# A change to a kernel

A Trainium2 kernel in raw Bass. Each change is traced through the code before it is run; then its result is given, and at the end why.

## The inputs

From the reference program:

~~~python
kernel_name = 'mk_conv_seq_d2_conv_nchw64_r4_22c021'
~~~

The reference program's inputs, by name, type and shape:

~~~text
x: float32 [8, 16, 64, 64]
L0_conv_ln_w: float32 [16]
L0_conv_ln_b: float32 [16]
L0_conv_dw_w: float32 [16, 1, 3, 3]
L0_conv_dw_b: float32 [16]
L0_conv_eca_w1: float32 [1, 1, 3]
L0_conv_eca_w2: float32 [1, 1, 3]
L0_conv_eca_w3: float32 [1, 1, 3]
L0_conv_eca_wc: float32 [1, 3, 3]
L0_conv_wq: float32 [16, 16]
L0_conv_wk: float32 [16, 16]
L0_conv_wv: float32 [16, 16]
L0_conv_down_w: float32 [8, 1, 2, 2]
L0_conv_down_b: float32 [8]
L0_conv_sa_w: float32 [1, 16]
L0_conv_sa_b: float32 [1]
L0_conv_po_w: float32 [16, 16]
L0_conv_po_b: float32 [16]
L1_conv_w_off: float32 [27, 16, 3, 3]
L1_conv_b_off: float32 [27]
L1_conv_w: float32 [16, 16, 3, 3]
L1_conv_b: float32 [16]
L1_conv_gamma: float32 [16]
L1_conv_beta: float32 [16]
~~~

## The kernel

This version passes the check below. Parts that the changes do not touch are left out, as marked.

~~~python
from contextlib import ExitStack
import numpy as np
import concourse.bass as bass
from concourse import mybir
F32 = mybir.dt.float32
BF16 = mybir.dt.bfloat16
ALU = mybir.AluOpType
ACT = mybir.ActivationFunctionType
AX = mybir.AxisListType
B, C, H, W = 8, 16, 64, 64
HW = H * W
P = B * C
# ... lines 13 to 17 left out
HE = H + SHIFT
K1 = WS * WS
K2 = (WS // 2) ** 2
CH = 512
NCH = HW // CH
RPC = CH // W
KK = 9
OC = 3 * KK
PAIRS = B // 2
BR = 4
NR = 2 * BR + 1
TOP = BR + 1
# ... lines 30 to 42 stand in the diff
    for name, n in spec:
        out[name] = (at, at + n)
        at += n
    return out, at
WCOL, NWC = _columns(_WCOLS)
RCOL, NRC = _columns(_RCOLS)
CCOL, NCC = _columns(_CCOLS)
def constants():
    c = np.zeros((P, NCC), np.float32)
    def put(name, a):
        c[:a.shape[0], CCOL[name][0]:CCOL[name][1]] = a.reshape(a.shape[0], -1)
    p = np.arange(P)
    bm = (p[:, None] // C == np.arange(B)).astype(np.float32)
    put("ident", np.eye(P, dtype=np.float32))
    put("bmask", bm)
    put("h0", bm * (p[:, None] % C < CS))
    put("h1", bm * (p[:, None] % C >= CS))
    put("ec", (p[:, None] % C == np.arange(C)).astype(np.float32))
# ... lines 61 to 68 stand in the diff
    put("xg", isx[:, None] * (np.arange(CH) % W)[None].astype(np.float32))
    put("jrel", np.tile(np.arange(NR) - float(BR), (P, 1)))
# ... lines 71 to 84 stand in the diff
        def sb(name, shape, dt=F32):
# ... lines 86 to 92 stand in the diff
        cst = sb("cst", [P, NCC])
        bcol = sb("bcol", [PAIRS * OC, 1])
        xp = sb("xp", [P, (H + 2) * (W + 2)])
# ... lines 96 to 102 stand in the diff
        flag = sb("flag", [1, 1], mybir.dt.int32)
        def cutter(name, n):
            region, at = sb(name, [P, n]), [0]
            def cut(k):
                if k is None:
                    at[0] = 0
                    return None
                at[0] += k
                assert at[0] <= n, (name, at[0], n)
                return region[:, at[0] - k:at[0]]
            return cut
        cut = cutter("region", 27680)
        xe = cut(HE * HE)
        qw = cut(HW)
        kw = cut(HW)
        vw = cut(HW)
        kv = cut(NWR * NWR * 2 * K2)
        x1 = cut(HW)
        ye = cut(HE * HE)
# ... lines 122 to 129 stand in the diff
        kb = cut2(2 * 2 * B * K1).rearrange("p (u w k) -> p u w k", u=2, w=2)
        kvb = cut2(2 * 2 * 2 * B * K2).rearrange("p (u w t k) -> p u w t k", u=2, w=2, t=2)
        ee = cut2(2 * B * (K1 + K2)).rearrange("p (u k) -> p u k", u=2)
        pts = cut2(2 * 5 * P).rearrange("p (u t k) -> p u t k", u=2, t=5)
        v0 = cut2(2 * 2 * P).rearrange("p (u w a b c) -> p u w a b c", u=2, w=2, a=4, b=2)
        v1 = cut2(2 * 2 * P).rearrange("p (u w k) -> p u w k", u=2, w=2)
        qs = cut2(2 * 2 * K1).rearrange("p (u w k) -> p u w k", u=2, w=2)
        vs = cut2(2 * 2 * 2 * K1).rearrange("p (u w d k) -> p u w d k", u=2, w=2, d=2)
        on = cut2(2 * P).rearrange("p (u k) -> p u k", u=2)
# ... lines 139 to 147 stand in the diff
        PS = ctx.enter_context(nc.psum_tensor("PS", [P, 8, 512], F32))
        def w_(name):
            return wr[:, WCOL[name][0]:WCOL[name][1]]
        def r_(name):
            return rp[:, RCOL[name][0]:RCOL[name][1]]
        def c_(name, parts=P):
            return cst[0:parts, CCOL[name][0]:CCOL[name][1]]
# ... lines 155 to 157 left out
        xe3, ye3, x13, xp3 = grid(xe, HE), grid(ye, HE), grid(x1, W), grid(xp[:, :], W + 2)
        x03 = grid(x0, W)
        img4 = img.rearrange("p (r k o) -> p r k o", k=KK, o=C)
        os4 = osam.rearrange("p (r g o) -> p r g o", g=PAIRS, o=C)
        aw4 = aw.rearrange("p (r k j) -> p r k j", k=KK, j=NR)
        mk4 = mk.rearrange("p (r g k) -> p r g k", g=PAIRS, k=KK)
        py4 = py.rearrange("p (r g k) -> p r g k", g=PAIRS, k=KK)
        kv4 = kv.rearrange("p (w t k) -> p w t k", t=2, k=K2)
        def mid(ap, n):
            return ap.unsqueeze(1).to_broadcast([ap.shape[0], n, ap.shape[1]])
        def end(ap, n):
            return ap.unsqueeze(len(ap.shape)).to_broadcast(list(ap.shape) + [n])
        def done(n, per=1):
            return (n + 3) * per
        def free(n, per=1):
            return (n + 1) * per
        x_in, w_in = sem("x_in"), sem("w_in")
        bd_ready, pads_ready = sem("bd_ready"), sem("pads_ready")
# ... lines 176 to 179 left out
        down_step, conv_step, eca_step = sem("down_step"), sem("conv_step"), sem("eca_step")
        eca_sum, eca_pre, eca_gate, eca_back = sem("eca_sum"), sem("eca_pre"), sem("eca_gate"), sem("eca_back")
        staged, s_ready, vt_ready, max_ready = sem("staged"), sem("s_ready"), sem("vt_ready"), sem("max_ready")
        sub_ready, exp_ready, sum_ready, rcp_ready = sem("sub_ready"), sem("exp_ready"), sem("sum_ready"), sem("rcp_ready")
        vt_out, pt_ready, pt_out, o_ready = sem("vt_out"), sem("pt_ready"), sem("pt_out"), sem("o_ready")
        on_ready, ot_ready, ye_out, yext_ready = sem("on_ready"), sem("ot_ready"), sem("ye_out"), sem("yext_ready")
# ... lines 186 to 196 stand in the diff
        u_ready, os_ready = sem("u_ready"), sem("os_ready")
        off_max, off_row, off_step, flag_ready = sem("off_max"), sem("off_row"), sem("off_step"), sem("flag_ready")
        abs_ready, part_ready = sem("abs_ready"), sem("part_ready")
# ... lines 200 to 217 stand in the diff
        def _(sp):
            sp.dma_start(x0, x.rearrange("b c h w -> (b c) (h w)")).then_inc(x_in, 16)
            for b in range(B):
                sp.dma_start(wr[C * b:C * (b + 1), :], wpack).then_inc(w_in, 16)
            sp.dma_start(rp[:, :], rpack.to_broadcast([P, NRC])).then_inc(w_in, 16)
# ... lines 223 to 248 stand in the diff
                             z[:, bass.ds(n * 1024, 1024)]).then_inc(stored, 16)
            sp.wait_ge(stored, 64)
        @block.gpsimd
        def _(pool):
            pool.memset(v0, 0.0).then_inc(pads_ready, 1)
            pool.memset(xp[:, :], 0.0).then_inc(pads_ready, 1)
# ... lines 255 to 263 left out
            with pool.Fori(0, 32 // 2) as step:
                i = step * 2
                for u in range(2):
# ... lines 267 to 271 left out
                    pool.tensor_tensor(
                        kb[:, u].rearrange("p w (b k) -> p w b k", b=B),
                        kw[:, bass.ds(n * 2 * K1, 2 * K1)].rearrange("p (w k) -> p w k", w=2).unsqueeze(2).to_broadcast([P, 2, B, K1]),
                        mid(c_("h0"), 2).unsqueeze(3).to_broadcast([P, 2, B, K1]), ALU.mult).then_inc(staged, 1)
                    pool.tensor_tensor(
                        kvb[:, u].rearrange("p w t (b k) -> p (w t) b k", b=B),
                        kv[:, bass.ds(n * 4 * K2, 4 * K2)].rearrange("p (w k) -> p w k", w=4).unsqueeze(2).to_broadcast([P, 4, B, K2]),
                        mid(c_("h1"), 4).unsqueeze(3).to_broadcast([P, 4, B, K2]), ALU.mult).then_inc(staged, 1)
            pool.wait_ge(ye_out, done(31))
# ... lines 281 to 352 stand in the diff
            v.tensor_scalar(bd[:, MEAN, :].rearrange("p (b c) -> p b c", b=B), end(bm, C), 1.0 / C, None, ALU.mult).then_inc(bd_ready, 1)
            for slot, name in ((WQ, "wq"), (WK, "wk"), (WV, "wv"), (PO, "po")):
                v.tensor_tensor(bd[:, slot, :].rearrange("p (b c) -> p b c", b=B), mid(w_(name), B), end(bm, C), ALU.mult).then_inc(bd_ready, 1)
            v.tensor_scalar(bd[:, SA, :].rearrange("p (b c) -> p b c", b=B), end(bm, C), w_("sa"), None, ALU.mult).then_inc(bd_ready, 1)
            for h in range(2):
                v.tensor_tensor(
                    woff[:, h].rearrange("p t (b k) -> p t b k", b=PAIRS),
# ... lines 360 to 366 stand in the diff
            with dve.Fori(0, NCH // 2) as step:
                i = step * 2
                for u in range(2):
                    n = i + u
                    rows = xe3[:, bass.ds(n * RPC, RPC), 0:W]
                    dve.wait_ge(mu_ready, done(n))
# ... lines 373 to 389 left out
            for tap in range(4):
                for t, src in enumerate((kw, vw)):
                    o = kv4[:, :, t, :].rearrange("p w (r s) -> p w r s", r=4)
                    s4 = src.rearrange("p (w r a s b) -> p a b w r s", r=4, a=2, s=4, b=2)[:, tap // 2, tap % 2]
                    if tap == 0:
                        ins = v.tensor_scalar(o, s4, w_("down")[:, 0:1], w_("down_b") if t == 0 else 0.0, ALU.mult, ALU.add)
                    else:
                        dve.wait_ge(down_step, 2 * tap - 1 + t)
                        ins = v.scalar_tensor_tensor(o, s4, w_("down")[:, tap:tap + 1], o, ALU.mult, ALU.add)
                    ins.then_inc(down_step, 1)
            taps = [(0, 0)] + [(dy, dx) for dy in (-1, 0, 1) for dx in (-1, 0, 1) if (dy, dx) != (0, 0)]
            for n, (dy, dx) in enumerate(taps):
                wcol = w_("dw")[:, 3 * (dy + 1) + dx + 1:3 * (dy + 1) + dx + 2]
                if n == 0:
                    ins = v.tensor_scalar(x13, xe3[:, 0:H, 0:W], wcol, w_("dw_b"), ALU.mult, ALU.add)
                else:
                    ra, rb, ca, cb = max(0, -dy), H - max(0, dy), max(0, -dx), W - max(0, dx)
                    dve.wait_ge(conv_step, n)
                    ins = v.scalar_tensor_tensor(x13[:, ra:rb, ca:cb], xe3[:, ra + dy:rb + dy, ca + dx:cb + dx], wcol,
# ... lines 409 to 418 left out
            for t in range(3):
                for j, d in enumerate((1, 2, 4)):
# ... lines 421 to 423 left out
                    if t == 0:
                        ins = v.tensor_scalar(zz, src, wc, None, ALU.mult)
# ... lines 426 to 494 left out
            with dve.Fori(0, NCH // 2) as step:
# ... lines 496 to 500 left out
                for u in range(2):
                    n = i + u
                    dve.wait_ge(po_ready, done(n))
                    v.scalar_tensor_tensor(xp3[:, bass.ds(n * RPC + 1, RPC), 1:1 + W], grid(PS[:, 2 + u, :], W), w_("po_b"),
                                           x03[:, bass.ds(n * RPC, RPC), :], ALU.add, ALU.add).then_inc(xl_ready, 1)
            with dve.Fori(0, NCH // 2) as step:
                i = step * 2
                for u in range(2):
# ... lines 509 to 524 stand in the diff
                    dve.wait_ge(aw_ready, p * NCH + NCH + LAST)
                    for r in range(RPC):
# ... lines 527 to 556 stand in the diff
                                ALU.add).then_inc(abs_ready, 1)
                with dve.Fori(0, PAIRS) as g:
                    with dve.Fori(0, NBLK) as band:
                        interpolate(g * NBLK + band, g, band)
                dve.wait_ge(os_ready, done(NBLK * PAIRS * H - 1))
            with dve.Fori(0, NCH // 2) as step:
# ... lines 563 to 577 left out
            with dve.Fori(0, 4) as n:
                dve.wait_ge(f_ready, n + 1)
                zc = z[:, bass.ds(n * 1024, 1024)]
                v.tensor_tensor(grid(zc, W), grid(zc, W), xp3[:, bass.ds(n * 16 + 1, 16), 1:1 + W], ALU.add).then_inc(r_ready, 1)
        @block.scalar
# ... lines 583 to 589 stand in the diff
                for u in range(2):
                    n = i + u
                    act.wait_ge(bd_ready, 11)
                    act.wait_ge(xc_ready, done(n))
                    act.wait_ge(var_ready, free(n))
# ... lines 595 to 647 left out
            with act.Fori(0, NCH // 2) as step:
                i = step * 2
                for u in range(2):
                    n = i + u
                    act.wait_ge(gate_ready, done(n))
                    act.wait_ge(tt_ready, free(n))
                    a.activation(two[:, u, CH:], PS[:, u, :], ACT.Sigmoid, bias=r_("sa_b")).then_inc(sg_ready, 1)
            with act.Fori(0, NCH // 2) as step:
# ... lines 656 to 661 stand in the diff
                                     PS[:, 4 + 2 * u + q, 0:4 * PAIRS * OC].rearrange("p (r g k) -> p r g k", r=4, k=OC)[:, :, :, 0:KK],
                                     ACT.Copy).then_inc(py_out, 1)
# ... lines 664 to 670 stand in the diff
                act.wait_ge(t_ready, free(n))
                act.wait_ge(ab_ready, done(n, 2))
# ... lines 673 to 702 stand in the diff
                    n = i + u
                    act.wait_ge(ot2_ready, done(n))
                    a.activation(z[:, bass.ds(n * CH, CH)], PS[:, u, :], ACT.Identity, bias=w_("b"),
                                 accum_out=small[:, bass.ds(n + 8, 1)]).then_inc(z_ready, 1)
            act.wait_ge(z_ready, done(NCH - 1))
# ... lines 708 to 716 left out
        def _(pe):
            def mm(o, l, r, start=True, stop=True):
                return nc.tensor.matmul(o, l, r, start=start, stop=stop)
# ... lines 720 to 750 left out
            def scores(n, u):
                pe.wait_ge(staged, done(n, 4))
                pe.wait_ge(sub_ready, 2 * n + 4)
                for w in range(2):
                    mm(PS[64 * w:64 * (w + 1), u, :], qs[:, u, w, :], kb[:, u, w, :])
                    ins = mm(PS[64 * w:64 * (w + 1), 2, 0:P], qs[:, u, w, :], kvb[:, u, w, 0, :])
# ... lines 757 to 762 left out
            def attend(n, u):
# ... lines 764 to 771 left out
                for w in range(2):
# ... lines 773 to 776 left out
                    ins = mm(PS[part, 3, P:2 * P], pts[:, u, 4, part], v1[:, u, w, :])
# ... lines 778 to 817 left out
            with pe.Fori(0, NCH // 2) as step:
                i = step * 2
                for u in range(2):
                    n = i + u
                    pe.wait_ge(om_out, free(n, 2))
                    for h in range(2):
                        for t in range(KK):
                            ins = mm(PS[0:PAIRS * OC, 2 * h + u, :], woff[:, h, t, :],
                                     xp3[:, bass.ds(n * RPC + t // 3, RPC), t % 3:t % 3 + W], start=t == 0, stop=t == KK - 1)
                        ins.then_inc(om_ready, 1)
                    pe.wait_ge(om_out, done(n, 2))
                    pe.wait_ge(py_out, free(n, 2))
                    pe.wait_ge(mk_out, free(n, 2))
                    for r in range(RPC):
                        for h in range(2):
# ... lines 833 to 843 stand in the diff
                pe.wait_ge(u_ready, free(n))
                for k in range(KK):
                    ins = mm(PS[:, 3 * u + k // 3, 144 * (k % 3):144 * (k % 3 + 1)], wt[:, u, k, :],
                             img4[:, bass.ds(y + k // 3 if band is None else band * NR + TOP, NR), k, :])
                ins.then_inc(t_ready, 1)
            pe.wait_ge(py_out, done(NCH - 1, 2))
# ... lines 850 to 868 stand in the diff
                    for r in range(RPC):
                        px(p * H + y0 + r + 1, y0 + r + 1)
                        taps(p * H + y0 + r, y0 + r, r % 2, band)
                for r in range(RPC):
                    y = H - RPC + r
# ... lines 874 to 880 stand in the diff
                    n = i + u
                    pe.wait_ge(ob_ready, done(n))
                    pe.wait_ge(z_ready, free(n))
                    for r in range(RPC):
                        for h in range(2):
                            ins = mm(PS[64 * h:64 * (h + 1), u, W * r:W * (r + 1)], two[:, u, 64 * r:64 * (r + 1)], ident[:, 64 * h:64 * (h + 1)])
# ... lines 887 to 891 left out
def kernel(**inputs):
# ... lines 893 to 906 left out
    rows = {"w1": a[L0 + "eca_w1"], "w2": a[L0 + "eca_w2"], "w3": a[L0 + "eca_w3"], "wc": a[L0 + "eca_wc"], "sa_b": a[L0 + "sa_b"]}
    consts, sel = constants()
# ... lines 909 to 921 left out
~~~

## The check

Each version is built for the chip and then run in the instruction-level simulator with its race detector on. The run must end, and the outputs must be finite and agree with the reference within bounds. A version can fail by a data race, a semaphore race, a deadlock, NaN or inf, wrong values, a read of memory that it has not written, or a refusal by the build. The simulator fills memory that was never written with NaN and refuses most reads of bytes that still belong to an earlier tile.

## Change 1, to the kernel above

~~~diff
--- before.py
+++ after.py
@@ -30,13 +30,14 @@
 NBLK = -(-H // NR)
 IR = TOP + NBLK * NR
 LN_EPS, BN_EPS = 1e-6, 1e-5
-SP3 = 32
+FOLD = 27
+AHEAD = NCH
 _WCOLS = [("wq", C), ("wk", C), ("wv", C), ("po", C), ("sa", 1), ("woff", KK * OC), ("w", KK * C),
           ("ln_w", 1), ("ln_b", 1), ("dw_b", 1), ("po_b", 1), ("dw", KK), ("down", 4), ("down_b", 1),
           ("b", 1), ("gamma", 1), ("beta", 1)]
 _RCOLS = [("w1", 3), ("w2", 3), ("w3", 3), ("wc", 9), ("sa_b", 1)]
 _CCOLS = [("ident", P), ("eps_ln", 1), ("eps_bn", 1), ("bmask", B), ("h0", B), ("h1", B), ("ec", C), ("bmt", P), ("osum", P),
-          ("negx", 1), ("m1", 1), ("m2", 1), ("kxadd", 1), ("xg", CH), ("jrel", NR),
+          ("negx", 1), ("kxadd", 1), ("xg", CH), ("jrel", NR),
           ("jabs", NBLK * NR), ("yabs", H * KK)]
 def _columns(spec):
     at, out = 0, {}
@@ -61,8 +62,6 @@
     put("bmt", bm.T)
     put("osum", (p[:, None] % C == p[None] % C).astype(np.float32))
     put("negx", -(p[:, None] % W).astype(np.float32))
-    put("m1", (p[:96, None] >= SP3).astype(np.float32))
-    put("m2", (p[:96, None] >= 2 * SP3).astype(np.float32))
     ch = np.arange(PAIRS * OC) % OC
     isx = (ch >= KK) & (ch < 2 * KK)
     put("kxadd", (isx * (ch % 3 - 1.0))[:, None].astype(np.float32))
@@ -71,14 +70,14 @@
     put("jabs", np.tile(np.arange(NBLK * NR) * 1.0, (P, 1)))
     y, k = np.meshgrid(np.arange(H), np.arange(KK), indexing="ij")
     put("yabs", np.tile((y + k // 3 - 1.0).reshape(1, -1), (P, 1)))
-    sel = np.zeros((96, KK, 2, W), np.float32)
+    sel = np.zeros((2, 3, KK, KK, 2, W), np.float32)
     for s in range(3):
         for h in range(2):
             for k in range(KK):
-                sel[s * SP3 + h * KK + k, k, h] = 1.0
+                sel[h, s, k, k, h] = 1.0
     put("eps_ln", np.full((P, 1), LN_EPS))
     put("eps_bn", np.full((P, 1), BN_EPS))
-    return c, sel.reshape(96, -1)
+    return c, sel.reshape(2 * 3 * KK, -1)
 def build(nc, x, wpack, rpack, boff, consts, selc, out):
     ctx = ExitStack()
     with ctx:
@@ -86,7 +85,7 @@
             return ctx.enter_context(nc.sbuf_tensor(name, shape, dt))
         def sem(name):
             return ctx.enter_context(nc.semaphore(name))
-        om_dram = nc.dram_tensor("om_scratch", (B * OC, HW), F32, kind="Internal").ap()
+        px_dram = nc.dram_tensor("px_scratch", (B, 3, KK, HW), BF16, kind="Internal").ap()
         x0t = sb("x0", [P, HW])
         wr = sb("wr", [P, NWC])
         rp = sb("rp", [P, NRC])
@@ -96,7 +95,7 @@
         bd = sb("bd", [P, 6, P])
         MEAN, WQ, WK, WV, PO, SA = range(6)
         woff = sb("woff", [P, 2, KK, PAIRS * OC])
-        selb = sb("selb", [96, KK, P], BF16)
+        selb = sb("selb", [2 * 3 * KK, KK, P], BF16)
         two = sb("two", [P, 2, 2 * CH])
         small = sb("small", [P, 64])
         ecab = sb("ecab", [B, 128])
@@ -122,8 +121,8 @@
         cut(None)
         img = cut(IR * KK * C)
         osam = cut(H * PAIRS * C)
-        st = cut(HW)
-        z = st
+        z = cut(HW)
+        sx = z[:, 0:HW // 2].bitcast(BF16)[0:2 * 3 * KK, :]
         aw = cut(H * KK * NR)
         mk = cut(H * PAIRS * KK)
         cut2 = cutter("region2", 7776)
@@ -139,9 +138,9 @@
         sm = cut2(2 * 3 * 2 * B).rearrange("p (u t k) -> p u t k", u=2, t=3)
         cut2(None)
         wt = cut2(2 * KK * P).rearrange("p (u k s) -> p u k s", u=2, k=KK)
-        uu = cut2(2 * KK * NR * C).rearrange("p (u a o) -> p u a o", u=2, o=C)
-        sx = cut2(HW // 2).bitcast(BF16)
-        tmpb = cut2(HW // 8).bitcast(BF16)
+        uu = cut2(4 * KK * NR * C).rearrange("p (u a o) -> p u a o", u=4, o=C)
+        spl = osam[:, 0:3 * 2 * CH].bitcast(BF16).rearrange("p (u s k) -> p u s k", u=2, s=3)
+        rest = osam[0:PAIRS * OC, 3 * 2 * CH:4 * 2 * CH]
         py = x0t[:, 0:H * PAIRS * KK]
         ab = x0t[:, H * PAIRS * KK:H * PAIRS * KK + 2 * KK * W].rearrange("p (u k) -> p u k", u=2)
         x0 = x0t[:, :]
@@ -186,11 +185,13 @@
         yc_ready, gate_ready, sg_ready, gx_ready = sem("yc_ready"), sem("gate_ready"), sem("sg_ready"), sem("gx_ready")
         tt_ready, po_ready, xl_ready = sem("tt_ready"), sem("po_ready"), sem("xl_ready")
         om_ready, om_out, tr_ready, py_out, mk_out = sem("om_ready"), sem("om_out"), sem("tr_ready"), sem("py_out"), sem("mk_out")
-        om_done = sem("om_done")
-        om_stored = [sem("om_stored0"), sem("om_stored1")]
+        hi_ready, rest_ready, mid_ready, lo_ready = sem("hi_ready"), sem("rest_ready"), sem("mid_ready"), sem("lo_ready")
+        px_done = sem("px_done")
+        px_stored = [sem("px_stored0"), sem("px_stored1")]
         zeros_ready = sem("zeros_ready")
         pool_turn = sem("pool_turn")
-        ox_in, ox_step, px_ready = sem("ox_in"), sem("ox_step"), sem("px_ready")
+        act_turn = sem("act_turn")
+        px_in, px_ready, row_out, fold_ready = sem("px_in"), sem("px_ready"), sem("row_out"), sem("fold_ready")
         is_ready, im_ready, im_out = sem("is_ready"), sem("im_ready"), sem("im_out")
         ad_ready, aa_ready, ar_ready, aw_ready = sem("ad_ready"), sem("aa_ready"), sem("ar_ready"), sem("aw_ready")
         bc_ready, ab_ready, wt_ready, t_ready = sem("bc_ready"), sem("ab_ready"), sem("wt_ready"), sem("t_ready")
@@ -200,18 +201,27 @@
         ob_ready, ot2_ready, z_ready, bn_step = sem("ob_ready"), sem("ot2_ready"), sem("z_ready"), sem("bn_step")
         bn_sum, bn_mean, bn_sq, bn_var, bn_std, bn_aff = [sem("bn_" + n) for n in "sum mean sq var std aff".split()]
         f_ready, r_ready, stored = sem("f_ready"), sem("r_ready"), sem("stored")
-        def branches(eng, passes):
+        def branches(eng, streams, passes):
             eng.wait_ge(flag_ready, 1)
             large = eng.value_load(flag[0:1, 0:1], min_val=0, max_val=1)
             with eng.If(large == 0):
-                with eng.Fori(0, PAIRS) as g:
-                    passes(g, g, None)
+                streams()
                 eng.nop()
             with eng.Else():
                 with eng.Fori(0, PAIRS) as g:
                     with eng.Fori(0, NBLK) as band:
                         passes(g * NBLK + band, g, band)
                 eng.nop()
+        def stream(eng, pair):
+            def chunks(f):
+                f(0, 0)
+                with eng.Fori(0, (NCH - 2) // 2) as i:
+                    f(2 * i + 1, 1)
+                    f(2 * i + 2, 0)
+                f(NCH - 1, 1)
+            with eng.Fori(0, PAIRS - 1) as g:
+                pair(g, False, chunks)
+            pair(PAIRS - 1, True, chunks)
         block = ctx.enter_context(nc.Block())
         LAST = 2
         @block.sync
@@ -223,26 +233,38 @@
             sp.dma_start(cst[:, :], consts).then_inc(w_in, 16)
             for b in range(PAIRS):
                 sp.dma_start(bcol[OC * b:OC * (b + 1), :], boff).then_inc(w_in, 16)
-            sp.dma_start(two[0:96, :, :].rearrange("p a b -> p (a b)")[:, 0:KK * P], selc).then_inc(w_in, 16)
-            sp.sem_inc(om_done, 2)
+            sp.dma_start(two[0:2 * 3 * KK, :, :].rearrange("p a b -> p (a b)")[:, 0:KK * P], selc).then_inc(w_in, 16)
+            sp.sem_inc(px_done, 2)
             with sp.Fori(0, NCH // 2) as step:
                 i = step * 2
                 for u in range(2):
                     n = i + u
-                    sp.wait_ge(om_out, done(n, 2))
-                    for h in range(2):
-                        sp.dma_start(om_dram[h * PAIRS * OC:(h + 1) * PAIRS * OC, bass.ds(n * CH, CH)],
-                                     two[0:PAIRS * OC, u, h * CH:(h + 1) * CH]).then_inc(om_stored[u], 16)
-                    sp.wait_ge(om_stored[u], 16 * i + 32)
-                    sp.sem_inc(om_done, 1)
-            sp.wait_ge(zeros_ready, 1)
-            def load_px(p, g, band):
-                sp.wait_ge(ox_step, 20 * p + 20)
-                for s in range(3):
-                    for h in range(2):
-                        sp.dma_start(st[SP3 * s + KK * h:SP3 * s + KK * (h + 1), :],
-                                     om_dram[bass.ds(g * OC + h * PAIRS * OC + KK, KK), :]).then_inc(ox_in, 16)
-            branches(sp, load_px)
+                    sp.wait_ge(lo_ready, done(n))
+                    for b in range(B):
+                        row, h = OC * (b % PAIRS) + KK, b // PAIRS
+                        sp.dma_start(px_dram[b, :, :, bass.ds(n * CH, CH)].rearrange("s k c -> k s c"),
+                                     spl[row:row + KK, u, :, h * CH:(h + 1) * CH]).then_inc(px_stored[u], 16)
+                    sp.wait_ge(px_stored[u], 16 * B * (step + 1))
+                    sp.sem_inc(px_done, 1)
+            def load_px(count, g, first, n):
+                for h in range(2):
+                    sp.dma_start(sx[3 * KK * h:3 * KK * (h + 1), bass.ds(first, n)],
+                                 px_dram[bass.ds(g + h * PAIRS, 1), :, :, bass.ds(first, n)].rearrange("b s k c -> (b s k) c")).then_inc(px_in, 16)
+                sp.wait_ge(px_in, 32 * count + 32)
+                sp.sem_inc(px_ready, 1)
+            def all_px():
+                with sp.Fori(0, NCH) as c:
+                    load_px(c, 0, c * CH, CH)
+                def next_px(g):
+                    with sp.Fori(0, NCH) as c:
+                        sp.wait_ge(bc_ready, done(g * H + c * RPC + RPC - 1))
+                        load_px((g + 1) * NCH + c, g + 1, c * CH, CH)
+                with sp.Fori(0, PAIRS - 1) as g:
+                    next_px(g)
+            def pass_px(p, g, band):
+                sp.wait_ge(bc_ready, p * H + LAST)
+                load_px(p, g, 0, HW)
+            branches(sp, all_px, pass_px)
             with sp.Fori(0, 4) as n:
                 sp.wait_ge(r_ready, n + 1)
                 sp.dma_start(out.rearrange("b c h w -> (b c) (h w)")[:, bass.ds(n * 1024, 1024)],
@@ -281,72 +303,97 @@
             pool.tensor_copy(ye3[:, 0:SHIFT, SHIFT:HE], ye3[:, H:HE, SHIFT:HE]).then_inc(yext_ready, 1)
             pool.wait_ge(yext_ready, 1)
             pool.tensor_copy(ye3[:, 0:H, 0:SHIFT], ye3[:, 0:H, W:HE]).then_inc(yext_ready, 1)
-            pool.wait_ge(xl_ready, done(NCH - 1))
-            pool.memset(st[0:96, :], 0.0).then_inc(zeros_ready, 1)
+            pool.sem_inc(rest_ready, 2)
+            with pool.Fori(0, NCH // 2) as step:
+                i = step * 2
+                for u in range(2):
+                    n = i + u
+                    pool.wait_ge(hi_ready, done(n))
+                    pool.wait_ge(lo_ready, n + 2)
+                    pool.sem_inc(pool_turn, 1)
+                    pool.tensor_tensor(rest, two[0:PAIRS * OC, u, :], spl[0:PAIRS * OC, u, 0, :], ALU.subtract).then_inc(rest_ready, 1)
             pool.memset(img, 0.0).then_inc(zeros_ready, 1)
             pool.memset(wt, 0.0).then_inc(zeros_ready, 1)
             pool.sem_inc(is_ready, 4)
             pool.sem_inc(ad_ready, 2)
             pool.sem_inc(aw_ready, 2)
-            pool.sem_inc(ox_step, 20)
-            pool.wait_ge(om_done, done(NCH - 1))
+            pool.sem_inc(fold_ready, 2)
+            pool.wait_ge(tr_ready, done(NCH - 1))
             pool.wait_ge(py_out, done(NCH - 1, 2))
             pool.wait_ge(mk_out, done(NCH - 1, 2))
+            def stage(g, yc, u, h):
+                pool.tensor_tensor(
+                    two[:, u, :].rearrange("p (r h c) -> p r h c", h=2, c=W)[:, :, h, :],
+                    xp3[:, bass.ds(RPC * yc + 1, RPC), 1:1 + W],
+                    c_("bmask")[:, bass.ds(g + h * PAIRS, 1)].unsqueeze(2).to_broadcast([P, RPC, W]),
+                    ALU.mult).then_inc(is_ready, 1)
+            def difference(g, yc, rows_of_band):
+                rows = bass.ds(RPC * yc, RPC)
+                pool.tensor_tensor(
+                    aw4[:, rows],
+                    py4[:, rows, bass.ds(g, 1), :].rearrange("p r g k -> p (r g) k").unsqueeze(3).to_broadcast([P, RPC, KK, NR]),
+                    mid(rows_of_band, RPC).unsqueeze(2).to_broadcast([P, RPC, KK, NR]), ALU.subtract).then_inc(ad_ready, 1)
+            def modulate(n, g, yc):
+                rows = bass.ds(RPC * yc, RPC)
+                pool.wait_ge(ar_ready, done(n))
+                pool.sem_inc(pool_turn, 1)
+                pool.tensor_tensor(
+                    aw4[:, rows], aw4[:, rows],
+                    mk4[:, rows, bass.ds(g, 1), :].rearrange("p r g k -> p (r g) k").unsqueeze(3).to_broadcast([P, RPC, KK, NR]),
+                    ALU.mult).then_inc(aw_ready, 1)
+            def tables_ahead():
+                pool.wait_ge(zeros_ready, 2)
+                with pool.Fori(0, NCH // 2) as step:
+                    for u in range(2):
+                        yc = step * 2 + u
+                        pool.wait_ge(im_ready, free(yc))
+                        pool.sem_inc(pool_turn, 1)
+                        for h in range(2):
+                            stage(0, yc, u, h)
+                difference(0, 0, c_("jrel"))
+                modulate(0, 0, 0)
+                def pair(g, last, chunks):
+                    def chunk(c, u, end=False):
+                        s = g * NCH + c
+                        for r in range(RPC):
+                            pool.wait_ge(u_ready, done(s * RPC + r))
+                            pool.sem_inc(pool_turn, 1)
+                            pool.tensor_tensor(uu[:, r % 4, FOLD:2 * FOLD, :], uu[:, r % 4, FOLD:2 * FOLD, :],
+                                               uu[:, r % 4, 0:FOLD, :], ALU.add).then_inc(fold_ready, 1)
+                            if r == 0 and not last:
+                                pool.wait_ge(bc_ready, done(s * RPC))
+                                pool.sem_inc(pool_turn, 1)
+                            if r < 2 and not last:
+                                stage(g + 1, c, u, r)
+                            nxt = (g + 1, 0) if end else (g, c + 1)
+                            if r == 2 and not (last and end):
+                                difference(*nxt, c_("jrel"))
+                            if r == 6 and not (last and end):
+                                modulate(s + 1, *nxt)
+                    chunks(lambda c, u: chunk(c, u, isinstance(c, int) and c == NCH - 1))
+                stream(pool, pair)
             def tables(p, g, band):
+                pool.wait_ge(zeros_ready, 2)
                 for yc in range(NCH):
-                    n, u = p * NCH + yc, yc % 2
-                    pool.wait_ge(im_ready, free(n))
+                    pool.wait_ge(im_ready, free(p * NCH + yc))
                     pool.sem_inc(pool_turn, 1)
                     for h in range(2):
-                        pool.tensor_tensor(
-                            two[:, u, :].rearrange("p (r h c) -> p r h c", h=2, c=W)[:, :, h, :],
-                            xp3[:, 1 + RPC * yc:1 + RPC * (yc + 1), 1:1 + W],
-                            c_("bmask")[:, bass.ds(g + h * PAIRS, 1)].unsqueeze(2).to_broadcast([P, RPC, W]),
-                            ALU.mult).then_inc(is_ready, 1)
-                pool.wait_ge(ox_in, 96 * p + 96)
-                pool.wait_ge(bc_ready, p * H + LAST)
-                pool.sem_inc(pool_turn, 1)
-                for q in range(4):
-                    part = st[0:96, q * 1024:(q + 1) * 1024]
-                    for j in range(5):
-                        if j == 0 or j == 2:
-                            ins = pool.tensor_scalar(tmpb[0:96, :], part, c_("m1" if j == 0 else "m2", 96), None, ALU.mult)
-                        elif j == 1 or j == 3:
-                            ins = pool.tensor_tensor(part, part, tmpb[0:96, :], ALU.subtract)
-                        else:
-                            ins = pool.tensor_copy(sx[0:96, q * 1024:(q + 1) * 1024], part)
-                        ins.then_inc(ox_step, 1)
-                        pool.wait_ge(ox_step, 20 * p + 20 + 5 * q + j + 1)
-                        pool.sem_inc(pool_turn, 1)
-                grid_rows = c_("jrel") if band is None else c_("jabs")[:, bass.ds(band * NR, NR)]
-                if band is not None:
-                    pool.wait_ge(abs_ready, 1)
+                        stage(g, yc, yc % 2, h)
+                pool.wait_ge(abs_ready, 1)
                 pool.wait_ge(u_ready, p * H + LAST)
                 pool.sem_inc(pool_turn, 1)
                 for yc in range(NCH):
-                    n = p * NCH + yc
-                    rows = slice(RPC * yc, RPC * (yc + 1))
-                    pool.tensor_tensor(
-                        aw4[:, rows],
-                        py4[:, rows, bass.ds(g, 1), :].rearrange("p r g k -> p (r g) k").unsqueeze(3).to_broadcast([P, RPC, KK, NR]),
-                        mid(grid_rows, RPC).unsqueeze(2).to_broadcast([P, RPC, KK, NR]), ALU.subtract).then_inc(ad_ready, 1)
+                    difference(g, yc, c_("jabs")[:, bass.ds(band * NR, NR)])
                 for yc in range(NCH):
-                    n = p * NCH + yc
-                    rows = slice(RPC * yc, RPC * (yc + 1))
-                    pool.wait_ge(ar_ready, done(n))
-                    pool.sem_inc(pool_turn, 1)
-                    pool.tensor_tensor(
-                        aw4[:, rows], aw4[:, rows],
-                        mk4[:, rows, bass.ds(g, 1), :].rearrange("p r g k -> p (r g) k").unsqueeze(3).to_broadcast([P, RPC, KK, NR]),
-                        ALU.mult).then_inc(aw_ready, 1)
-            branches(pool, tables)
+                    modulate(p * NCH + yc, g, yc)
+            branches(pool, tables_ahead, tables)
         @block.vector
         def _(dve):
             v = nc.vector
             for s, n in ((xc_ready, 2), (rstd_ready, 2), (xn_ready, 2), (ln_ready, 2), (k_out, 2),
                          (max_ready, 4), (sub_ready, 4), (sum_ready, 4), (rcp_ready, 2), (on_ready, 4),
                          (yc_ready, 2), (gx_ready, 2), (tt_ready, 2), (xl_ready, 2), (om_out, 4),
-                         (u_ready, 2), (os_ready, 2), (ob_ready, 2)):
+                         (mid_ready, 2), (lo_ready, 2), (u_ready, 2), (os_ready, 2), (ob_ready, 2)):
                 dve.sem_inc(s, n)
             dve.wait_ge(w_in, 240)
             bm = c_("bmask")
@@ -360,7 +407,7 @@
                     w_("woff").rearrange("p (t k) -> p t k", k=OC).unsqueeze(2).to_broadcast([P, KK, PAIRS, OC]),
                     mid(bm[:, PAIRS * h:PAIRS * (h + 1)], KK).unsqueeze(3).to_broadcast([P, KK, PAIRS, OC]),
                     ALU.mult).then_inc(bd_ready, 1)
-            v.tensor_copy(selb[:, :, :].rearrange("p k m -> p (k m)"), two[0:96, :, :].rearrange("p a b -> p (a b)")[:, 0:KK * P]).then_inc(bd_ready, 1)
+            v.tensor_copy(selb[:, :, :].rearrange("p k m -> p (k m)"), two[0:2 * 3 * KK, :, :].rearrange("p a b -> p (a b)")[:, 0:KK * P]).then_inc(bd_ready, 1)
             v.tensor_scalar(bcol[:, :], bcol[:, :], c_("kxadd", PAIRS * OC), None, ALU.add).then_inc(bd_ready, 1)
             v.memset(ecab[:, :], 0.0).then_inc(bd_ready, 1)
             dve.wait_ge(bd_ready, 11)
@@ -509,16 +556,43 @@
                     n = i + u
                     dve.wait_ge(om_ready, done(n, 2))
                     dve.wait_ge(tr_ready, free(n))
-                    dve.wait_ge(om_done, free(n))
+                    dve.wait_ge(rest_ready, free(n))
                     for h in range(2):
                         v.scalar_tensor_tensor(two[0:PAIRS * OC, u, h * CH:(h + 1) * CH], PS[0:PAIRS * OC, 2 * h + u, :],
                                                bcol[:, :], c_("xg", PAIRS * OC), ALU.add, ALU.add).then_inc(om_out, 1)
+                    dve.wait_ge(rest_ready, done(n))
+                    v.tensor_copy(spl[0:PAIRS * OC, u, 1, :], rest).then_inc(mid_ready, 1)
+                    dve.wait_ge(mid_ready, done(n))
+                    v.tensor_tensor(spl[0:PAIRS * OC, u, 2, :], rest, spl[0:PAIRS * OC, u, 1, :], ALU.subtract).then_inc(lo_ready, 1)
             dve.wait_ge(py_out, done(NCH - 1, 2))
             v.tensor_reduce(small[:, 10:11], py, AX.X, ALU.max, apply_absolute_value=True).then_inc(off_max, 1)
             dve.wait_ge(off_row, 1)
             v.reduce_max(small[0:1, 11:12], PS[0:1, 3, 0:P], axis=AX.X).then_inc(off_step, 1)
             dve.wait_ge(off_step, 1)
             v.tensor_scalar(flag[:, :], small[0:1, 11:12], float(BR), None, ALU.is_gt).then_inc(flag_ready, 1)
+            def products(n, y, u, u4):
+                dve.wait_ge(t_ready, done(n))
+                v.tensor_tensor(
+                    uu[:, u4].rearrange("p (b a) o -> p b a o", b=3), PS[:, 3 * u:3 * u + 3, 0:432].rearrange("p b (a o) -> p b a o", o=C),
+                    aw4[:, bass.ds(y, 1), :, :].rearrange("p y (b k) j -> p (y b) (k j)", b=3).unsqueeze(3).to_broadcast([P, 3, 3 * NR, C]),
+                    ALU.mult).then_inc(u_ready, 1)
+            def total(y, g):
+                return os4[:, bass.ds(y, 1), bass.ds(g, 1), :].rearrange("p y g o -> p (y g o)")
+            def interpolate_all():
+                def pair(g, last, chunks):
+                    def add(n, y, u):
+                        dve.wait_ge(fold_ready, done(n))
+                        v.tensor_reduce(total(y, g), uu[:, u, FOLD:, :].rearrange("p a o -> p o a"), AX.X, ALU.add).then_inc(os_ready, 1)
+                    def chunk(c, u):
+                        s = g * NCH + c
+                        dve.wait_ge(aw_ready, done(s))
+                        for r in range(RPC):
+                            products(s * RPC + r, c * RPC + r, r % 2, r % 4)
+                            if r > 0 or not isinstance(c, int) or c > 0:
+                                add(s * RPC + r - 1, c * RPC + r - 1, (r - 1) % 4)
+                    chunks(chunk)
+                    add(g * H + H - 1, H - 1, 3)
+                stream(dve, pair)
             def interpolate(p, g, band):
                 with dve.Fori(0, H // RPC) as step:
                     y0 = step * RPC
@@ -527,30 +601,19 @@
                         u = r % 2
                         y = y0 + r
                         n = p * H + y
-                        dve.wait_ge(t_ready, done(n))
-                        for b in range(3):
-                            ins = v.tensor_tensor(
-                                uu[:, u, 27 * b:27 * (b + 1), :], PS[:, 3 * u + b, 0:432].rearrange("p (a o) -> p a o", o=C),
-                                aw4[:, bass.ds(y, 1), 3 * b:3 * b + 3, :].rearrange("p y k j -> p (y k j)").unsqueeze(2).to_broadcast([P, 27, C]),
-                                ALU.mult)
-                        ins.then_inc(u_ready, 1)
+                        products(n, y, u, u)
                         dve.wait_ge(u_ready, done(n))
-                        total = os4[:, bass.ds(y, 1), bass.ds(g, 1), :].rearrange("p y g o -> p (y g o)")
-                        if band is None:
-                            v.tensor_reduce(total, uu[:, u].rearrange("p a o -> p o a"), AX.X, ALU.add).then_inc(os_ready, 1)
-                        else:
-                            dve.wait_ge(os_ready, n + LAST)
-                            v.tensor_reduce(small[:, 16:32], uu[:, u].rearrange("p a o -> p o a"), AX.X, ALU.add).then_inc(part_ready, 1)
-                            dve.wait_ge(part_ready, n + 1)
-                            v.tensor_tensor(total, total, small[:, 16:32], ALU.add).then_inc(os_ready, 1)
+                        dve.wait_ge(os_ready, n + LAST)
+                        v.tensor_reduce(small[:, 16:32], uu[:, u].rearrange("p a o -> p o a"), AX.X, ALU.add).then_inc(part_ready, 1)
+                        dve.wait_ge(part_ready, n + 1)
+                        v.tensor_tensor(total(y, g), total(y, g), small[:, 16:32], ALU.add).then_inc(os_ready, 1)
             dve.wait_ge(flag_ready, 1)
             large = dve.value_load(flag[0:1, 0:1], min_val=0, max_val=1)
             with dve.If(large == 0):
-                with dve.Fori(0, PAIRS) as g:
-                    interpolate(g, g, None)
+                interpolate_all()
                 dve.wait_ge(os_ready, done(PAIRS * H - 1))
             with dve.Else():
-                dve.wait_ge(zeros_ready, 3)
+                dve.wait_ge(px_done, done(NCH - 1))
                 v.memset(osam, 0.0).then_inc(off_step, 1)
                 dve.wait_ge(off_step, 2)
                 v.tensor_tensor(py4, py4, c_("yabs").rearrange("p (r k) -> p r k", k=KK).unsqueeze(2).to_broadcast([P, H, PAIRS, KK]),
@@ -583,7 +646,7 @@
         def _(act):
             a = nc.scalar
             for s, n in ((sq_ready, 2), (std_ready, 2), (q_out, 2), (v_out, 2), (exp_ready, 2), (vt_out, 6), (pt_out, 4),
-                         (ye_out, 2), (sg_ready, 2), (mk_out, 4), (py_out, 4), (im_out, 6), (ab_ready, 4), (wt_ready, 4), (aa_ready, 2), (ar_ready, 2), (z_ready, 2)):
+                         (ye_out, 2), (sg_ready, 2), (hi_ready, 2), (row_out, 2), (mk_out, 4), (py_out, 4), (im_out, 6), (ab_ready, 4), (wt_ready, 4), (aa_ready, 2), (ar_ready, 2), (z_ready, 2)):
                 act.sem_inc(s, n)
             with act.Fori(0, NCH // 2) as step:
                 i = step * 2
@@ -656,6 +719,9 @@
                 i = step * 2
                 for u in range(2):
                     n = i + u
+                    act.wait_ge(om_out, done(n, 2))
+                    act.wait_ge(px_done, free(n))
+                    a.activation(spl[0:PAIRS * OC, u, 0, :], two[0:PAIRS * OC, u, :], ACT.Copy).then_inc(hi_ready, 1)
                     act.wait_ge(tr_ready, done(n))
                     for q in range(2):
                         a.activation(py4[:, bass.ds(n * RPC + 4 * q, 4)],
@@ -664,7 +730,7 @@
                         a.activation(mk4[:, bass.ds(n * RPC + 4 * q, 4)],
                                      PS[:, 4 + 2 * u + q, 0:4 * PAIRS * OC].rearrange("p (r g k) -> p r g k", r=4, k=OC)[:, :, :, 2 * KK:3 * KK],
                                      ACT.Sigmoid).then_inc(mk_out, 1)
-            def row(n, y, u):
+            def row(n, u, slot=None):
                 act.wait_ge(bc_ready, done(n))
                 a.activation(ab[:, u, 0:320], PS[:, 6, 0:320], ACT.Abs, bias=c_("negx")).then_inc(ab_ready, 1)
                 a.activation(ab[:, u, 320:576], PS[:, 7, 0:256], ACT.Abs, bias=c_("negx")).then_inc(ab_ready, 1)
@@ -673,30 +739,54 @@
                 for h in range(2):
                     a.activation(wt[W * h:W * (h + 1), u, :, W * h:W * (h + 1)],
                                  ab[W * h:W * (h + 1), u, :].rearrange("p (k c) -> p k c", k=KK), ACT.Relu, bias=1.0, scale=-1.0).then_inc(wt_ready, 1)
-            act.wait_ge(zeros_ready, 3)
+                    if slot is None or h == 1:
+                        continue
+                    a.activation(img4[:, bass.ds(slot, 1)].rearrange("p r k o -> p (r k o)"), PS[:, 7, 256:400], ACT.Copy).then_inc(row_out, 1)
+            def image_chunk(n, yc, u):
+                act.wait_ge(im_ready, done(n))
+                act.sem_inc(act_turn, 1)
+                for b, k in enumerate((3, 3, 2)):
+                    a.activation(img4[:, bass.ds(RPC * yc + TOP + 3 * b, k)], PS[:, 4 * u + b, 0:144 * k].rearrange("p (r k o) -> p r k o", k=KK, o=C),
+                                 ACT.Copy).then_inc(im_out, 1)
+            def hat(n, yc, stage):
+                rows = aw4[:, bass.ds(RPC * yc, RPC)].rearrange("p r k j -> p (r k j)")
+                act.wait_ge((ad_ready, aa_ready)[stage], done(n))
+                act.sem_inc(act_turn, 1)
+                if stage == 0:
+                    a.activation(rows, rows, ACT.Abs).then_inc(aa_ready, 1)
+                else:
+                    a.activation(rows, rows, ACT.Relu, bias=1.0, scale=-1.0).then_inc(ar_ready, 1)
+            def weights_ahead():
+                act.wait_ge(zeros_ready, 2)
+                with act.Fori(0, (NCH - 2) // 2) as step:
+                    for u in range(2):
+                        image_chunk(step * 2 + u, step * 2 + u, u)
+                image_chunk(NCH - 2, NCH - 2, 0)
+                hat(0, 0, 0)
+                hat(0, 0, 1)
+                def pair(g, last, chunks):
+                    def chunk(c, u):
+                        s = g * NCH + c
+                        first, end = (isinstance(c, int) and c == e for e in (0, NCH - 1))
+                        for r in range(RPC):
+                            slot = TOP + H - RPC + r if first else None if last else c * RPC + (TOP - RPC + r)
+                            row(s * RPC + r, r % 2, slot)
+                            if r in (3, 5) and not (last and end):
+                                hat(s + 1, 0 if end else c + 1, (r - 3) // 2)
+                    chunks(chunk)
+                stream(act, pair)
             def weights(p, g, band):
+                act.wait_ge(zeros_ready, 2)
                 act.wait_ge(t_ready, p * H + LAST)
                 for yc in range(NCH):
-                    n, u = p * NCH + yc, yc % 2
-                    act.wait_ge(im_ready, done(n))
-                    for b, k in enumerate((3, 3, 2)):
-                        r = TOP + RPC * yc + 3 * b
-                        a.activation(img4[:, r:r + k], PS[:, 4 * u + b, 0:144 * k].rearrange("p (r k o) -> p r k o", k=KK, o=C), ACT.Copy).then_inc(im_out, 1)
-                for yc in range(NCH):
-                    n = p * NCH + yc
-                    rows = aw4[:, RPC * yc:RPC * (yc + 1)].rearrange("p r k j -> p (r k j)")
-                    act.wait_ge(ad_ready, done(n))
-                    a.activation(rows, rows, ACT.Abs).then_inc(aa_ready, 1)
-                for yc in range(NCH):
-                    n = p * NCH + yc
-                    rows = aw4[:, RPC * yc:RPC * (yc + 1)].rearrange("p r k j -> p (r k j)")
-                    act.wait_ge(aa_ready, done(n))
-                    a.activation(rows, rows, ACT.Relu, bias=1.0, scale=-1.0).then_inc(ar_ready, 1)
+                    image_chunk(p * NCH + yc, yc, yc % 2)
+                for stage in range(2):
+                    for yc in range(NCH):
+                        hat(p * NCH + yc, yc, stage)
                 with act.Fori(0, H // RPC) as step:
-                    y0 = step * RPC
                     for r in range(RPC):
-                        row(p * H + y0 + r, y0 + r, r % 2)
-            branches(act, weights)
+                        row(p * H + step * RPC + r, r % 2)
+            branches(act, weights_ahead, weights)
             with act.Fori(0, NCH // 2) as step:
                 i = step * 2
                 for u in range(2):
@@ -833,11 +923,23 @@
                             ins = mm(PS[64 * h:64 * (h + 1), 4 + 2 * u + r // 4, (r % 4) * PAIRS * OC:(r % 4 + 1) * PAIRS * OC],
                                      two[0:PAIRS * OC, u, h * CH + r * W:h * CH + (r + 1) * W], ident[0:PAIRS * OC, 0:PAIRS * OC])
                     ins.then_inc(tr_ready, 1)
-            def px(n, y):
+            def image_row(bank, at, u, r):
+                return mm(PS[:, bank, at:at + KK * C], two[:, u, P * r:P * (r + 1)], w_("w"))
+            def image_chunk(n, u):
+                pe.wait_ge(is_ready, done(n, 2))
+                pe.wait_ge(im_out, free(n, 3))
+                for r in range(RPC):
+                    ins = image_row(4 * u + r // 3, 144 * (r % 3), u, r)
+                ins.then_inc(im_ready, 1)
+            def px(n, y, image=None, before=False):
                 pe.wait_ge(ab_ready, 2 * n + 4)
+                if before:
+                    pe.wait_ge(row_out, n + 2)
+                if image is not None:
+                    image_row(7, 256, *image)
                 for k in range(KK):
                     o = PS[:, 6, W * k:W * (k + 1)] if k < 5 else PS[:, 7, W * (k - 5):W * (k - 4)]
-                    ins = mm(o, selb[:, k, :], sx[0:96, bass.ds(y * W, W)])
+                    ins = mm(o, selb[:, k, :], sx[:, bass.ds(y * W, W)])
                 ins.then_inc(bc_ready, 1)
             def taps(n, y, u, band):
                 pe.wait_ge(wt_ready, done(n, 2))
@@ -850,19 +952,39 @@
             pe.wait_ge(mk_out, done(NCH - 1, 2))
             pe.wait_ge(off_max, 1)
             mm(PS[0:1, 3, 0:P], small[:, 10:11], ident).then_inc(off_row, 1)
+            def sample_all():
+                with pe.Fori(0, (NCH - 2) // 2) as step:
+                    for u in range(2):
+                        image_chunk(step * 2 + u, u)
+                image_chunk(NCH - 2, 0)
+                pe.wait_ge(im_out, done(NCH - 2, 3))
+                pe.wait_ge(is_ready, done(NCH - 1, 2))
+                pe.wait_ge(px_ready, 1)
+                px(0, 0, image=(1, 0))
+                def pair(g, last, chunks):
+                    def chunk(c, u):
+                        s = g * NCH + c
+                        first, end = (isinstance(c, int) and c == e for e in (0, NCH - 1))
+                        here = first or not last
+                        for r in range(RPC):
+                            n = s * RPC + r
+                            if r < RPC - 1:
+                                px(n + 1, c * RPC + r + 1, (1 - u, r + 1) if here else None, here)
+                            elif not (last and end):
+                                pe.wait_ge(px_ready, s + 2)
+                                if not last:
+                                    pe.wait_ge(is_ready, done(s + AHEAD, 2))
+                                px(n + 1, 0 if end else (c + 1) * RPC, (u, 0) if not last else None, here)
+                            taps(n, c * RPC + r, r % 2, None)
+                    chunks(chunk)
+                stream(pe, pair)
             def sample(p, g, band):
                 pe.wait_ge(u_ready, p * H + LAST)
                 pe.wait_ge(ab_ready, 2 * (p * H + LAST))
                 for yc in range(NCH):
-                    n, u = p * NCH + yc, yc % 2
-                    pe.wait_ge(is_ready, done(n, 2))
-                    pe.wait_ge(im_out, free(n, 3))
-                    for r in range(RPC):
-                        ins = mm(PS[:, 4 * u + r // 3, 144 * (r % 3):144 * (r % 3 + 1)],
-                                 two[:, u, P * r:P * (r + 1)], w_("w"))
-                    ins.then_inc(im_ready, 1)
+                    image_chunk(p * NCH + yc, yc % 2)
                 pe.wait_ge(im_out, (p * NCH + NCH + LAST) * 3)
-                pe.wait_ge(ox_step, 20 * p + 40)
+                pe.wait_ge(px_ready, p + 1)
                 px(p * H, 0)
                 with pe.Fori(0, (H - RPC) // RPC) as step:
                     y0 = step * RPC
@@ -874,7 +996,7 @@
                     if r < RPC - 1:
                         px(p * H + y + 1, y + 1)
                     taps(p * H + y, y, r % 2, band)
-            branches(pe, sample)
+            branches(pe, sample_all, sample)
             with pe.Fori(0, NCH // 2) as step:
                 i = step * 2
                 for u in range(2):
~~~

### Trace

1. The diff in order.
- Constants: FOLD=27 and AHEAD=8 come in; `m1` and `m2` go; `sel` becomes 54 rows.
- Buffers: `px_scratch` (bf16) replaces `om_scratch`; `selb` has 54 partitions; `sx` lies in `z`; `uu` has 4 slots; `spl` and `rest` lie in `osam`.
- Semaphores: hi, rest, mid, lo, px_done, px_stored, px_in, act_turn, row_out and fold_ready are added.
- SP: stores three bf16 parts and reloads them by chunk.
- Pool: computes `rest`, stages the next pair, builds the next weights, folds products.
- DVE: splits, multiplies three banks at once, delays the reduction.
- ACT: writes the hi part, image rows and hats between rows.
- PE: puts an image row in bank 7 columns 256:400 before `px`.

2. Space. Region: IR=77, so img is 11088, osam 4096, z 4096, aw 5184 and mk 2304, in all 26768 of 27680. Region2: wt 2304 + uu 5184 = 7488 of 7776. `spl` takes 3072 words (6144 bf16 = 2·3·1024), and `rest` takes words 3072:4096 of osam. `sx` is 2048 words, or 4096 bf16. Everything fits.

3. Selector. `sel[h,s,k,k,h]` puts row 27h+9s+k against column block k, half h. `load_px` writes rows 27h..27h+26 from `(b s k)` with b=g+4h, in the same order. The store takes `row = OC*(b%4)+KK` and half b//4, which are the old x rows. K=54 for both operands, starting at partition 0. The w_in count is 8+1+1+4+1=15 DMAs, 240. It agrees.

4. Is the split loop ordered? For n=0, DVE raises om_out; ACT waits `done(0,2)`, writes hi and makes hi_ready 3; Pool needs hi 3 and lo 2, both present, and makes rest_ready 3; DVE writes mid, waits, then writes lo. For n=2, ACT needs px_done 3, meaning SP has finished reading slot 0. DVE writes mid only after rest(2), which follows hi(2) and so that px_done. Pool rewrites `rest` after lo(n-1). DVE rewrites `two[u]` after rest_ready n+1, which covers Pool's read and ACT's read, and tr_ready covers PE. For n=7, each wait points to n-2 or to the current n upstream, so no cycle appears.

5. Stores. Eight DMAs of 16 give 128 per trip, and SP waits `16*B*(step+1)` on the slot's own semaphore, which is the full count. The Trainium skill's DMA page says only the full count proves that data landed; no partial count is used. Reloads come after these waits on SP. `px_in` rises 32 per load and is waited in full before px_ready rises.

6. Can old readers of osam's bytes meet spl writes? These bytes were kw and vw. The spl write follows om_out, whose convolution consumes xp produced after attention. The opening wait of that PE loop stands in left-out lines. The removed `xl_ready` wait on Pool is replaced by hi_ready, from the same chain. Later osam is written by DVE after t_ready, through wt, ab, bc and px_ready, which SP raises after all stores. The Else branch waits px_done 10. Closed.

7. Start of the stream. Pool stages yc=0..7; yc=7 needs im_ready 8, i.e. chunk 5. PE runs chunks 0..6, then waits im_out 27 (6+21) and is_ready 20 (4+16). Chunk 6 uses banks 0..2 and chunk 5 banks 4..6, all drained before px uses 6 and 7. Chunk 7 stays in two[1] and is consumed row by row. Pool's tr_ready wait and earlier hi waits protect `two` from its old readers on PE and ACT.

8. Bank 7. `px(n)` waits ab_ready 2n+4 and row_out n+2, both meaning ACT has finished row n-1 there; only then comes `image_row`. The later `start=True` matmuls clear bits, not data, as the Trainium skill's PSUM page says, so columns 256:400 remain. In the last pair after its first chunk neither side counts row_out. At r=7 of that first chunk `here` is still true, and row 7 has incremented. The counts meet.

9. Does the image overwrite rows still needed? At chunk 1, r=0 (y=8), ACT writes slot 5, and in general slot y-3. bc_ready(n) follows taps(n-2), so live taps start at slot y-1. Chunk 0 writes 61+r for the current pair. At r=2 slot 63 is written after taps of the preceding y=63 completed. Row y=51 is the first needing slot 61, long after. The highest slot read is 73, below 77, and zero pads remain.

10. `two` slots. Chunk c stages next-pair chunk c into two[c%2] after bc_ready of row 8c. The former contents were last read by px row 8c-1. At c=1 the old chunk 7 was last read at row 7, before px(8). PE needs `done(s+8,2)` = 2s+22, and Pool has given 4+16+2(s+1). Equal.

11. `sx` reuse. SP overwrites chunk c after px of its row 7. PE waits px_ready s+2 for chunk s+1, exactly the load count. At pair end, chunk 0 of the next pair needs only bc of row 7, so no cycle.

12. Products and fold. Three PSUM banks at 0:432 give [P,3,27,16]; aw gives [P,3,27] broadcast to 16, with contiguous merges. Its VectorE instruction has one PSUM input, and the skill allows multi-bank reads. Pool adds rows 0:27 into 27:54 in SBUF; the reduction takes 27:81, so all 81 terms are counted once. products(4) reuses slot 0 after add(0), which waited fold(0). Row 63 uses slot 3, matching the final add; r=0 gives (-1)%4=3.

13. Does Pool block the stream? Difference s+1 is at r=2, ACT hats after rows 3 and 5, modulation at r=6. ad_ready reaches s+4, as waited. ACT row 5 needs t(3) and bc(5), whose chains need no fold past row 3. DVE's next chunk waits aw done(s+1), given at r=6. The aw rows written belong to another chunk, already consumed in the previous pair.

14. Else branch. SP waits bc p·64+2, loads 4096 columns and raises px_ready to p+1, which PE awaits. No fold is used, and the reduction covers 81 rows. `zeros_ready` is 2 everywhere.

15. Forecast: no fault is found. The riskiest access is PE's image row in bank 7 beside ACT's reads, closed by `pe.wait_ge(row_out, n + 2)` together with the ab_ready wait. Residual risk lies in left-out initial increments and operand rules of the builder.

Verdict before the run: it passes the check (chance of passing: 81 in 100).

### Result

The version passed the check.

## Why change 1 passed

A near version failed with a semaphore race:

~~~text
SemaphoreRace: PE (I-6001) waits for semaphore $162 px_in >= 32, which can be met by SP (I-201) (incremented it to 16), SP (I-212) (incremented it to 32) and also by SP (I-201) (incremented it to 240), SP (I-212) (incremented it to 256): on hardware the wait may pass after either.
~~~

From that version to this one (the hunks that bear on the fault; 5 others are left out):

~~~diff
--- before.py
+++ after.py
@@ -192,5 +192,5 @@
         pool_turn = sem("pool_turn")
         act_turn = sem("act_turn")
-        px_in, row_out, fold_ready = sem("px_in"), sem("row_out"), sem("fold_ready")
+        px_in, px_ready, row_out, fold_ready = sem("px_in"), sem("px_ready"), sem("row_out"), sem("fold_ready")
         is_ready, im_ready, im_out = sem("is_ready"), sem("im_ready"), sem("im_out")
         ad_ready, aa_ready, ar_ready, aw_ready = sem("ad_ready"), sem("aa_ready"), sem("ar_ready"), sem("aw_ready")
@@ -247,20 +247,22 @@
                     sp.wait_ge(px_stored[u], 16 * B * (step + 1))
                     sp.sem_inc(px_done, 1)
-            def load_px(g, first, n):
+            def load_px(count, g, first, n):
                 for h in range(2):
                     sp.dma_start(sx[3 * KK * h:3 * KK * (h + 1), bass.ds(first, n)],
                                  px_dram[bass.ds(g + h * PAIRS, 1), :, :, bass.ds(first, n)].rearrange("b s k c -> (b s k) c")).then_inc(px_in, 16)
+                sp.wait_ge(px_in, 32 * count + 32)
+                sp.sem_inc(px_ready, 1)
             def all_px():
                 with sp.Fori(0, NCH) as c:
-                    load_px(0, c * CH, CH)
+                    load_px(c, 0, c * CH, CH)
                 def next_px(g):
                     with sp.Fori(0, NCH) as c:
                         sp.wait_ge(bc_ready, done(g * H + c * RPC + RPC - 1))
-                        load_px(g + 1, c * CH, CH)
+                        load_px((g + 1) * NCH + c, g + 1, c * CH, CH)
                 with sp.Fori(0, PAIRS - 1) as g:
                     next_px(g)
             def pass_px(p, g, band):
                 sp.wait_ge(bc_ready, p * H + LAST)
-                load_px(g, 0, HW)
+                load_px(p, g, 0, HW)
             branches(sp, all_px, pass_px)
             with sp.Fori(0, 4) as n:
@@ -958,5 +960,5 @@
                 pe.wait_ge(im_out, done(NCH - 2, 3))
                 pe.wait_ge(is_ready, done(NCH - 1, 2))
-                pe.wait_ge(px_in, 32)
+                pe.wait_ge(px_ready, 1)
                 px(0, 0, image=(1, 0))
                 def pair(g, last, chunks):
@@ -970,5 +972,5 @@
                                 px(n + 1, c * RPC + r + 1, (1 - u, r + 1) if here else None, here)
                             elif not (last and end):
-                                pe.wait_ge(px_in, 32 * s + 64)
+                                pe.wait_ge(px_ready, s + 2)
                                 if not last:
                                     pe.wait_ge(is_ready, done(s + AHEAD, 2))
@@ -983,5 +985,5 @@
                     image_chunk(p * NCH + yc, yc % 2)
                 pe.wait_ge(im_out, (p * NCH + NCH + LAST) * 3)
-                pe.wait_ge(px_in, 32 * p + 32)
+                pe.wait_ge(px_ready, p + 1)
                 px(p * H, 0)
                 with pe.Fori(0, (H - RPC) // RPC) as step:
~~~

The weakest place is the reload of `sx`. Each `load_px` issues two DMAs that add 16 each to `px_in`, and `all_px` issues eight chunk loads with no wait on data that PE must still release.

In the near version PE waited on `px_in` itself. SP's loop let all eight loads be in flight, so the count could run from 16 and 32 to 240 and 256 (8 × 32). The message says `px_in >= 32` can be met by either end.

The rule comes from the DMA skill page: a DMA runs on up to 16 engines that finish independently, so with several DMAs in flight on one semaphore an intermediate value does not show which bytes landed. A later chunk could fill the count before chunk 0 landed. The message agrees.

Here SP runs `sp.wait_ge(px_in, 32 * count + 32)` after each pair of DMAs, then `sp.sem_inc(px_ready, 1)`. Only one chunk's two DMAs are in flight, and SP needs their full sum. PE waits for `px_ready` at 1, `s + 2` or `p + 1`, each reached by one ordered SP increment.

Five other hunks of the near diff are left out as not bearing on the fault, and their separate effect was not run.

On a chip. No chip run of this version is shown, and a pass in the simulator leaves that open.

The trace in hindsight. The forecast was right. Step 5 decided it: "`px_in` rises 32 per load and is waited in full before px_ready rises", which is the line the near version lacked. Step 11's count holds: loads 0 to s+1 give `px_ready` s+2. One sentence of step 4 is false: it says that each wait points to n-2 or to the current n, but Pool's `pool.wait_ge(lo_ready, n + 2)` starts from 2 and so points to lo(n-1), as the same step says earlier. That earlier iteration does not depend on n, so the conclusion that there is no cycle stands. The final step ranked bank 7 as the riskiest access, while the recorded failure of the near version lay in `px_in`, which the trace had already closed. Step 6 rests partly on a left-out opening wait and on the left-out `SHIFT`, and the starting counts of `t_ready`, `bc_ready` and `im_ready` are not printed; the pass settles these for the simulator only.

To carry over. When a loop of DMA loads shares one completion semaphore with a consumer on another engine, check that the consumer waits for the full sum of all the loads, or that the issuer waits for each load's full count before it issues the next, or that it issues the next only after the consumer's wait for the loads before it, or that the consumer waits on a separate semaphore raised after the issuer's wait for the full count.
